# A change to a kernel

A Trainium2 kernel in raw Bass. Each change is traced through the code before it is run; then its result is given, and at the end why.

## The inputs

The reference program's inputs, by name, type and shape:

~~~text
x: float32 [3125, 256]
src: int32 [50000]
dst: int32 [50000]
L0_gnn_W: float32 [256, 256]
L0_gnn_att_src: float32 [4, 64]
L0_gnn_att_dst: float32 [4, 64]
L0_gnn_bias: float32 [256]
L0_mix_Wqkv: float32 [768, 256]
L0_mix_bqkv: float32 [768]
L0_mix_Wproj: float32 [256, 256]
L0_mix_bproj: float32 [256]
L0_mix_temperature: float32 [1, 8, 1, 1]
L0_ffn_Wg: float32 [8, 256]
L0_ffn_bg: float32 [8]
L0_ffn_W1: float32 [8, 1024, 256]
L0_ffn_b1: float32 [8, 1024]
L0_ffn_W2: float32 [8, 256, 1024]
L0_ffn_b2: float32 [8, 256]
~~~

## The kernel

This version passes the check below. Parts that the changes do not touch are left out, as marked.

~~~python
from contextlib import ExitStack, contextmanager
import concourse.bass as bass
from concourse import mybir
F32 = mybir.dt.float32
I32 = mybir.dt.int32
U32 = mybir.dt.uint32
BF16 = mybir.dt.bfloat16
U8 = mybir.dt.uint8
ALU = mybir.AluOpType
ACT = mybir.ActivationFunctionType
X = mybir.AxisListType.X
ds = bass.ds
P = 128
N = 3125
D = 256
E = 50000
GH, GD = 4, 64
MH, MD = 8, 32
NE, HID = 8, 1024
NT = -(-N // P)
TAIL = N - (NT - 1) * P
NP = NT * P
KD = D // P
HC = HID // P
AH = 2 * GH
SQ = MD // 2
QC = P // MD
NQC = SQ // QC
BW = 512
NBK = -(-NP // BW)
RQ = NBK * KD
ZR = RQ * NQC
# ... lines 33 to 35 left out
NG = EPAD // GE
NS = NG + NT - 1
TE = GE // P
NSP = 2 * P
SB = 2
NBT = NS // SB
# ... lines 42 to 48 stand in the diff
BIG = 1e30
TOPK = 2
JB = 4
NJ = (TOPK * N + NE * (P - 1)) // P
NJ += NJ % 2
EPS_LN = 1e-5
# ... lines 55 to 59 left out
        self.eng, self.sem, self.n, self.i, self.per, self.k = eng, sem, 0, None, 0, 0
# ... lines 61 to 78 left out
def skewed(loop, n, w, parts):
    far = max(lag for _, lag in parts)
    def turn(i, q):
        for part, lag in parts:
            d = (q - lag) // w
            if isinstance(i, int):
                t = i * w + q - lag
                if 0 <= t < n:
                    part(t, t % w, t // w)
            else:
                part(i * w + (q - lag), (q - lag) % w, i + d if d else i)
# ... lines 90 to 99 left out
def gps_layer(nc, x, src, dst, wcat, wgt, att_src, att_dst, gbias, bqkv, wpt, bproj, temp,
# ... lines 101 to 104 left out
    def sem(name):
        return ctx.enter_context(nc.semaphore(name))
    def dram(name, shape, dt=F32):
        return nc.dram_tensor(name, shape, dt, kind="Internal").ap()
    def ap(t, off, pairs):
        return bass.AP(t.tensor, t.offset + off, pairs)
    def rows(t, n, w, off=0):
        return ap(t, off, [[0, n], [1, w]])
    with ctx:
        XW = 6
        XC = -(-NT // XW)
        LW = 5
        LC = NT // LW
        assert LC * LW == NT
        h_d = dram("h_d", [NP, D])
# ... lines 120 to 131 left out
        arena = sb("arena", [P, AW + GW])
        res = sb("res", [P, NT, D])
        acc = sb("acc", [P, NT * ACOL])
        identf = sb("identf", [P, P])
# ... lines 136 to 138 left out
        iota_f = sb("iota_f", [P, P])
        iota_p = sb("iota_p", [P, 1])
        nas = sb("nas", [P, NT, AH])
        small = sb("small", [P, 612])
        A = arena[:, :]
        G = arena[:, AW:AW + GW]
        C = acc[:, :]
        S = small[:, :]
        def view(base, off, words, pat=None, **kw):
            v = base[:, off:off + words]
            return v.rearrange(pat, **kw) if pat else v
        AP0 = KD * NP
        W0 = AP0 + 11008
        RG0 = W0 + 2304
        OH0 = RG0 + NBUF * SB * TE * ACOL
# ... lines 154 to 204 left out
        assert o <= W0, o
        sk = [sb(f"sk{g}", [P, 1]) for g in range(KD)]
        sv = [sb(f"sv{g}", [P, 1]) for g in range(KD)]
# ... lines 208 to 214 stand in the diff
        NL = NS // LS
        dlb = [view(b_, o_, 1280).bitcast(BF16) for b_, o_ in
               ((A, DL0), (A, DL0 + 1280), (C, 0), (C, 2744), (A, RG0), (A, RG0 + 1280), (A, RG0 + 2560), (A, RG0 + 3840))]
        dl_of = [m if m < 4 else (4, 5, 6, 7, 0, 1)[(m - 4) % 6] for m in range(NL)]
        dl_use = [dl_of[:m].count(dl_of[m]) for m in range(NL)]
        assert NL * LS == NS and LS * GE // 2 == 1280 and 4 * 1280 <= (NBUF - 2) * SB * TE * ACOL
        w1_s = view(A, 0, NE * KD * HID, "p (e k n) -> p e k n", e=NE, k=KD)
        w2_s = view(A, NE * KD * HID, NE * HC * D, "p (e c n) -> p e c n", e=NE, c=HC)
# ... lines 223 to 229 stand in the diff
        rsd = view(A, G20 + 225, NT)
# ... lines 231 to 275 left out
        assert o <= RG0 + (NBUF - 2) * SB * TE * ACOL and LB * (NM // 2 + NM // 4) <= 9408
        QO = AP0 + 9408
        pd0 = view(A, QO, NQC * P)
# ... lines 279 to 286 stand in the diff
        scot = view(A, WM0 + EP * GH, EP * GH, "p (e h) -> p e h", h=GH)
# ... lines 288 to 308 left out
        tsrc = view(tables, 0, NS * TE).bitcast(I32)
# ... lines 310 to 317 left out
        ps = ctx.enter_context(nc.psum_tensor("ps", [P, 8, 512], F32))
# ... lines 319 to 326 left out
        S_A = S_T + 4
# ... lines 328 to 333 stand in the diff
        HALF = NL // 2 * LS * TE
# ... lines 335 to 349 left out
        def width(b):
# ... lines 351 to 356 stand in the diff
        v_step, a_step, g_step, p_step = sem("vector_steps"), sem("scalar_steps"), sem("gpsimd_steps"), sem("tensor_steps")
# ... lines 358 to 363 left out
        s_xn = sem("normalized_tiles")
# ... lines 365 to 368 left out
        s_prv = sem("qkv_psum_read")
# ... lines 370 to 382 left out
        s_scd = sem("score_rows_stored")
        s_scl = sem("edge_scores_loaded")
# ... lines 385 to 404 left out
        s_mor = sem("mix_added")
# ... lines 406 to 414 left out
        s_bres = sem("bias_rows_loaded")
# ... lines 416 to 424 left out
        s_gg = [sem(f"rows_gathered{u}") for u in range(NBUF)]
# ... lines 426 to 431 left out
        s_agg = sem("messages_summed")
        s_accd = sem("sums_added")
# ... lines 434 to 440 stand in the diff
        s_var2 = sem("variances2_ready")
        s_sd2 = sem("deviations2_ready")
        s_shf = sem("shifts_ready")
        s_xn2 = sem("tokens_normalized")
        s_gt = sem("tokens_transposed")
        s_gtc = sem("tokens_transposed_in_sbuf")
        s_gs = sem("gate_scores")
        s_gw = sem("gate_weights_loaded")
# ... lines 449 to 453 left out
        s_xst = sem("normalized_rows_stored")
# ... lines 455 to 461 stand in the diff
        s_w1c = sem("first_weights_copied")
# ... lines 463 to 479 left out
        s_sct = sem("scores_by_edge")
# ... lines 481 to 487 stand in the diff
        o = 0
# ... lines 489 to 499 left out
        iota_e, cnt_e, ntl, endj, basej = (word(NE) for _ in range(5))
# ... lines 501 to 503 left out
        rowval = word(1)
        shift2 = word(NT)
        wait_w = word(NT)
        mv2 = word(2 * NT, pat="p (t s) -> p t s", s=2)
# ... lines 508 to 514 left out
        NH = NT * GH
        has, mlog, slog, mtop, den, f1, f2 = (tail(NH, "p (t h) -> p t h", h=GH) for _ in range(7))
        dlog = tail(2 * NH, "p (w t h) -> p w t h", w=2, h=GH)
        dexp = tail(2 * NH, "p (w t h) -> p w t h", w=2, h=GH)
        hall = qT
        stats2 = view(G, 800, NT * 6, "p (t s) -> p t s", s=6)
        NX = NT * NE
        bgb = tail(NE)
        wg_s = tail(KD * NE, "p (k e) -> p k e", k=KD)
        gsc = tail(NX, "p (t e) -> p t e", e=NE)
        top = tail(NX, "p (t e) -> p t e", e=NE)
        topi = tail(NX, "p (t e) -> p t e", e=NE).bitcast(U32)
# ... lines 527 to 532 left out
        zeros_e = tail(32)
# ... lines 534 to 541 left out
        g2T = [view(tables, u * D, D, "p (k n) -> p k n", k=KD) for u in range(2)]
        assert o <= GW, o
        wait_s = sb("deviations2", [P, NT])[:, :]
# ... lines 545 to 549 left out
        posi = [sb(f"posi{k}", [P, NT], I32) for k in range(2)]
# ... lines 551 to 557 stand in the diff
        xf = [view(C, 512 + u * D, D) for u in range(JB)] + [view(G, 1000 + NE * D + u * D, D) for u in range(XF - JB)]
        assert 1000 + NE * D + (XF - JB) * D <= GW and NJ % XF == 0
        HH = HID // 2
        EO = 512 + JB * D
# ... lines 562 to 567 left out
        def over(v, n):
            return ap(v, 0, [list(q) for q in v.ap] + [[0, n]])
        def under(v, n):
            q = [list(z) for z in v.ap]
            return ap(v, 0, [q[0], [0, n]] + q[1:])
# ... lines 573 to 575 left out
        def own_rows(c, g):
            return hall[:, g, c * LW * P:(c + 1) * LW * P].rearrange("p (t c) -> p t c", t=LW)
        def late(t, lag):
            return not isinstance(t, int) or t >= lag
        xt = x[0:(NT - 1) * P, :].rearrange("(t p) c -> p t c", p=P)
# ... lines 581 to 583 left out
        def _(sp):
# ... lines 585 to 642 left out
            def load_locals(m):
# ... lines 644 to 646 left out
                sp.dma_start(dlb[dl_of[m]], bass.AP(d.tensor, d.offset, [[0, P], [1, LS * GE]])).then_inc(s_dl[dl_of[m]], 16)
# ... lines 648 to 652 left out
            sp.wait_ge(s_scl, 16 * JB * 4 + 1)
# ... lines 654 to 657 left out
            sp.dma_start(xn_d[NP:NP + P, :], zrow).then_inc(s_zero, 16)
            sp.wait_ge(s_wl, 2)
            sp.dma_start(wpt_s, wpt).then_inc(s_wpt, 16)
# ... lines 661 to 697 stand in the diff
        @block.gpsimd
        def _(pool):
            st = Steps(pool, g_step)
            pool.memset(res[:, NT - 1, :], 0.0).then_inc(s_const, 1)
# ... lines 702 to 713 left out
            for s in range(QC):
# ... lines 715 to 720 left out
                             allow_small_or_imprecise_dtypes=True))
# ... lines 722 to 732 stand in the diff
                                            bass.IndirectOffsetOnAxis(gi[:, g:g + 1], 0)).then_inc(s_ga, 16)
# ... lines 734 to 738 left out
            for u in range(2):
                idx = bass.IndirectOffsetOnAxis(gs_i[:, u:u + 1], 0)
                pool.indirect_dma_start(sl_src[:, u, :], None, src_d, idx).then_inc(s_slg, 16)
# ... lines 742 to 781 stand in the diff
            def load_tokens(j):
                if j >= XF:
                    pool.wait_ge(s_ft, j - XF + 1)
                pool.indirect_dma_start(xf[j % XF], None, xn_d,
                                        bass.IndirectOffsetOnAxis(pidx[:, j:j + 1], 0)).then_inc(s_fx[j % XF], 16)
# ... lines 787 to 795 left out
            pool.wait_ge(s_res, 16 * (LC + 1))
# ... lines 797 to 802 left out
        def _(act):
            A_ = nc.scalar
# ... lines 805 to 809 left out
            for h in range(GH):
                q = GD * (h % 2)
# ... lines 812 to 819 stand in the diff
# ... lines 820 to 822 left out
            def keep_T(t, u):
                act.wait_ge(s_xt, t + 1)
                A_.copy(xT[:, :, t * P:(t + 1) * P], ps[:, u, 0:D].rearrange("p (k n) -> p k n", k=KD)).then_inc(s_xtc, 1)
            def rows_out(t):
                act.wait_ge(s_hp, t + 1)
                A_.copy(hrow[t], ps[:, 4 + t % 2, 0:HX]).then_inc(s_hrow, 1)
                act.copy(nas[:, t, :], ps[:, 4 + t % 2, D:HX]).then_inc(s_nas, 1)
            for t in range(NT + 1):
                if t < NT:
                    keep_T(t, t % XB)
                if t == 0:
                    act.wait_ge(s_wa, 1)
                    act.copy(wh_s[:, :, D:HX], ps[:, 7, 0:KD * AH].rearrange("p (k n) -> p k n", k=KD)).then_inc(s_wac, 1)
# ... lines 836 to 840 left out
            A_.copy(asr, nas[:, :, 0:GH]).then_inc(s_nas, 1)
# ... lines 842 to 849 left out
            for q in range(4):
                act.wait_ge(s_fq, FP * (q + 1))
                if q >= 2:
                    act.wait_ge(s_scd, 16 * (q - 1))
                act.copy(fst[q % 2], ps[:, 6 + q % 2, 0:EF]).then_inc(s_fe, 1)
            act.wait_ge(s_ga, 16 * EI)
# ... lines 856 to 870 stand in the diff
                        ins = A_.activation(v, v, ACT.Copy, scale=wm[:, m + k, h:h + 1])
# ... lines 872 to 876 left out
            def squares(t):
                u = t % 2
                act.wait_ge(s_prv, t + 1)
                if t:
                    act.wait_ge(s_ss, t)
                A_.activation(qksq, qk[u], ACT.Square).then_inc(s_sq, 1)
            def norms(t):
# ... lines 884 to 887 left out
                A_.activation(rn[u], ssq[u], ACT.Sqrt).then_inc(s_nrm, 1)
            def wrap(t):
                u = t % XE
                act.wait_ge(s_qn, t + 1)
                A_.copy(ext[u][:, :, 2 * MD + 1:EW], ext[u][:, :, MD + 1:MD + 1 + SQ]).then_inc(s_kx, 1)
# ... lines 893 to 969 left out
            def squares_of_sums(n):
# ... lines 971 to 978 left out
                if c == 1:
# ... lines 980 to 982 left out
                    A_.activation(z16[:, 0:w], ps[:, 5, 0:w], ACT.Square).then_inc(s_z16s, 1)
                if c == 2:
                    act.wait_ge(s_dn, r + 1)
# ... lines 986 to 1012 stand in the diff
            def tokens_T2(j, u, i):
                act.wait_ge(s_ft, j + 1)
                if late(j, 2):
                    act.wait_ge(s_f1, 2 * j - 2)
                A_.copy(xfT[u], ps[:, 7 * u, 0:D].rearrange("p (k n) -> p k n", k=KD)).then_inc(s_ftc, 1)
            def hidden(j, u, i):
# ... lines 1019 to 1021 left out
                for n_ in range(2):
                    act.wait_ge(s_f1, 2 * j + (1 + n_))
                    for c in range(n_ * HC // 2, (n_ + 1) * HC // 2):
                        last = A_.activation(hT[u][:, c, :], ps[:, 1 + 2 * u + n_, (c % 4) * P:(c % 4 + 1) * P], ACT.Relu,
                                             bias=b1_s[:, ds(ej * HC + c, 1)])
# ... lines 1027 to 1030 left out
        def _(pe):
            MM, TR = nc.tensor.matmul, nc.tensor.transpose
# ... lines 1033 to 1118 left out
            for i in range(NQ + 1):
# ... lines 1120 to 1123 left out
                if i == CHAIN // JB - 1:
                    pe.wait_ge(s_below, NT)
                    MM(ps[:, 5, 256:288], onesf[:, :], cnt, start=True, stop=True).then_inc(s_side, 1)
                if i in SIDE:
                    side(SIDE.index(i))
            pe.wait_ge(s_w, 16 * 4)
# ... lines 1130 to 1136 stand in the diff
                    if b:
                        pe.wait_ge(s_accd, SB * (b - 1) + s + 1)
                    for k in range(TE):
                        m = s * TE + k
                        last = MM(ps[:, 6 + s, 0:ACOL], oh[b % OB][:, m, :], gb[u][:, m, :],
                                  start=(k == 0), stop=(k == TE - 1))
                    last.then_inc(s_agg, 1)
# ... lines 1144 to 1147 left out
            def project(t):
                if t:
                    pe.wait_ge(s_prv, t)
# ... lines 1151 to 1317 left out
            def use(n):
# ... lines 1319 to 1329 left out
                    return
# ... lines 1331 to 1336 stand in the diff
                    pair_sums(n)
                if n:
                    use(n - 1)
                if n < ZR:
# ... lines 1341 to 1373 stand in the diff
            pe.wait_ge(s_sel, 3)
            MM(ps[0:1, 2, 0:P], ejc, identf[:, :], start=True, stop=True).then_inc(s_pre, 1)
            for k in range(TOPK):
                for t in range(NT):
                    if t in SLOT_AT:
                        pe.wait_ge(s_slots, len(SLOT_AT) * k + SLOT_AT.index(t) + 1)
                    n = P if t < NT - 1 else TAIL
                    last = MM(ps[:, 3, 0:2 * NJ], lo1[k][0:n, t, :], slotv[k][0:n, t, :, :].rearrange("p v j -> p (v j)"),
# ... lines 1382 to 1388 stand in the diff
                if late(j, 2):
                    pe.wait_ge(s_ftc, j - 1)
                for k in range(KD):
                    last = TR(ps[:, 7 * (u % 2), k * P:(k + 1) * P], xf[u][:, k * P:(k + 1) * P], identf[:, :])
# ... lines 1393 to 1415 left out
        def _(dve):
# ... lines 1417 to 1672 left out
            def accumulate(b, s, t=None):
                if t is None:
                    t = tile_of(b, s)
                dve.wait_ge(s_agg, b * SB + s + 1)
                if b or s:
                    dve.wait_ge(s_accd, b * SB + s)
                q = acc[:, ds(t * ACOL, ACOL)]
# ... lines 1680 to 1686 stand in the diff
                    if b >= OB:
                        dve.wait_ge(s_agg, SB * (b - OB + 1))
                    ins = V.tensor_tensor(oh[b % OB], under(iota_f[:, :], SB * TE), over(tdl[:, m:m + SB * TE], P), ALU.is_equal)
                    if b < whole:
                        ins.then_inc(s_msg, 1)
# ... lines 1692 to 1698 stand in the diff
                dve.wait_ge(s_scl, 16 * 4 * JB + 1)
                dve.wait_ge(s_dlst, 32)
                for h in range(GH):
                    ins = V.tensor_tensor_scan(fwd[:, :, h], fadd, sco[:, h, :], -BIG, ALU.add, ALU.max)
# ... lines 1703 to 1792 left out
# ... lines 1793 to 1799 stand in the diff
# ... lines 1800 to 1857 left out
            def inverses(r):
                w = width(r // KD)
                dve.wait_ge(s_rbc, r + 1)
                st(V.reciprocal(rbc[r % 2][:, 0:w], rbc[r % 2][:, 0:w]))
# ... lines 1862 to 1956 stand in the diff
            for k in range(TOPK):
                ins = V.tensor_tensor(msk[k], under(iota_e, NT), over(ti[:, :, k], NE), ALU.is_equal)
# ... lines 1959 to 1963 left out
            dve.wait_ge(s_fine, 2)
# ... lines 1965 to 2021 left out
            def results(j, u, i):
# ... lines 2023 to 2029 left out
# ... lines 2030 to 2036 stand in the diff
# ... lines 2037 to 2064 left out
~~~

## The check

Each version is built for the chip and then run in the instruction-level simulator with its race detector on. The run must end, and the outputs must be finite and agree with the reference within bounds. A version can fail by a data race, a semaphore race, a deadlock, NaN or inf, wrong values, a read of memory that it has not written, or a refusal by the build. The simulator fills memory that was never written with NaN and refuses most reads of bytes that still belong to an earlier tile.

## Change 1, to the kernel above

~~~diff
--- before.py
+++ after.py
@@ -42,7 +42,8 @@
 NBUF, OB = 8, 3
 KA = 2
 CN, CD = 2, 1
-EN, ED = 27, 28
+EN, ED = 3, 2
+EB, GO = 6, 5
 assert NS % SB == 0 and NG * GE == EPAD
 ACOL = D + 2 * GH
 PAD_DST = 4096
@@ -208,7 +209,15 @@
         pairf = sb("pairf", [P, NQC, P])
         pair16 = sb("pair16", [P, P])
         nodes = sb("nodes", [P, 1])
-        gb = [view(A, RG0 + u * SB * TE * ACOL, SB * TE * ACOL, "p (k c) -> p k c", c=ACOL) for u in range(NBUF)]
+        GBW = SB * TE * ACOL
+        resf = res[:, :, :].rearrange("p t c -> p (t c)")
+        gb = [view(A, RG0 + u * GBW, GBW, "p (k c) -> p k c", c=ACOL) for u in range(NBUF)]
+        gb += [view(resf, u * GBW, GBW, "p (k c) -> p k c", c=ACOL) for u in range(EB)]
+        assert EB * GBW <= NT * D
+        OWN = LW * D
+        own4 = [view(A, RG0 + g * LW * P, LW * P, "p (t c) -> p t c", t=LW) for g in range(KD)]
+        brow = [view(A, W0 + u * D, D) for u in range(2)]
+        g2P = [view(A, W0 + 2 * D + u * 2 * D, 2 * D) for u in range(2)]
         oh = [view(A, OH0 + u * SB * TE * P, SB * TE * P, "p (k v) -> p k v", v=P) for u in range(OB)]
         wm = view(A, WM0, NS * TE * AH, "p (m c) -> p m c", c=AH)
         LS = 10
@@ -223,7 +232,7 @@
         W2 = NE * KD * HID
         WEND = W2 + NE * HC * D
         W1P = 4
-        assert KD * NP % W1P == 0 and (RG0 - KD * NP) % W1P == 0 and (WEND - RG0) % W1P == 0
+        assert KD * NP % W1P == 0 and (RG0 - KD * NP) % W1P == 0 and (WEND - RG0 - OWN) % W1P == 0
         stats = view(A, G20, NT * 6, "p (t s) -> p t s", s=6)
         mv = view(A, G20 + 150, NT * 2, "p (t s) -> p t s", s=2)
         rstd = view(A, G20 + 200, NT)
@@ -279,8 +288,6 @@
         pd1 = view(A, QO + 512, NQC * P)
         pdm = view(A, QO + 1024, NQC * P)
         zrow = view(A, OH0, D)
-        bres_s = view(A, OH0 + 260, D)
-        bres2 = view(A, OH0 + 516, D)
         pde = view(A, OH0 + 772, MD)
         pdf = view(A, OH0 + 804, 3 * MD)
         sco = view(A, WM0, EP * GH, "p (h e) -> p h e", h=GH)
@@ -328,6 +335,23 @@
         S_END = S_A + ZR + 1
         whole = (S_T - S_EDGE) * CN // CD
         early = whole + S_A - S_T
+        S_X = -(-(NBT - early) * ED // EN)
+        OWN_AT = (S_X + 2, S_X + 5, S_X + 9, S_X + 13)
+        ADD_AT = (S_X + 6, S_X + 10, S_X + 14, S_X + 18)
+        TURN_AT = tuple(S_X + 10 + 4 * c + k for c in range(3) for k in range(3))
+        BEST_AT = (S_X + 14, S_X + 18)
+        UNITS = [(c * LW + 2 * k, min(c * LW + 2 * k + 2, (c + 1) * LW)) for c in range(3) for k in range(3)]
+        PAIRS = len(UNITS)
+        UNITS += [(t, t + 1) for t in range(3 * LW, NT)]
+        assert LC == 5 and TURN_AT[-1] == ZR and UNITS[PAIRS - 1][1] == 3 * LW
+        def units(c):
+            return 3 * (c + 1) if c < 3 else PAIRS + (c - 2) * LW
+        def turn_bank(u):
+            return 6 if u < PAIRS or u % 2 == 0 else 5
+        def buf(b):
+            return NBUF + b if b < EB else (b - EB + GO) % NBUF
+        def turn(b):
+            return (b - EB) // NBUF
         KW = MD + SQ
         kwin = ps[:, 5, 0:MH * KW].rearrange("p (h c) -> p h c", c=KW)
         LOC_A, LOC_B, LOC_C, LOC_D, LOC_E = 2, 3, 4, 5, 8
@@ -351,6 +375,8 @@
             return min(BW, NP - b * BW)
         s_const = sem("constants_ready")
         s_x = [sem(f"node_rows_loaded{c}") for c in range(XC)]
+        s_hl = s_x
+        HL_BASE = 32
         s_w = sem("projection_weights_loaded")
         s_asr = sem("source_scores_stored")
         s_attd = sem("att_loaded")
@@ -434,7 +460,9 @@
         s_w1 = sem("expert_weights_loaded")
         s_w2 = sem("late_expert_weights_loaded")
         s_own = sem("own_messages")
-        s_hl = sem("own_rows_loaded")
+        s_o4 = sem("last_own_rows_loaded")
+        s_ge = sem("first_rows_gathered")
+        s_gr = sem("gate_scores_read")
         s_att2 = sem("own_messages_added")
         s_fin = sem("final_factors")
         s_fine = sem("final_weights")
@@ -455,7 +483,7 @@
         s_slots = sem("slot_onehots")
         s_perm = sem("slot_words_summed")
         s_fx = s_gg
-        FX_BASE = [16 * SB * TE * len(range(u, NBT, NBUF)) for u in range(NBUF)]
+        FX_BASE = [16 * SB * TE * sum(buf(b) == u for b in range(EB, NBT)) for u in range(NBUF)]
         assert NBUF == 2 * JB
         s_ft = sem("expert_tokens_transposed")
         s_ftc = sem("expert_tokens_in_sbuf")
@@ -481,7 +509,6 @@
         s_slw = sem("slot_values_placed")
         s_dpu = sem("local_onehots_used")
         s_wc = sem("weight_columns_placed")
-        s_bias = sem("biases_added")
         s_side = sem("side_products")
         s_sided = sem("side_products_read")
         s_rbc = sem("denominators_in_sbuf")
@@ -551,7 +578,6 @@
         b1_s = sb("b1_s", [P, NE * HC])
         xn2 = view(C, 0, NT * D, "p (t c) -> p t c", t=NT)
         lo1 = [view(C, k * NT * P, NT * P, "p (t r) -> p t r", t=NT) for k in range(2)]
-        resf = res[:, :, :].rearrange("p t c -> p (t c)")
         slotv = [resf[:, k * NT * 2 * NJ:(k + 1) * NT * 2 * NJ].rearrange("p (t v j) -> p t v j", t=NT, v=2) for k in range(2)]
         xfT = [view(C, u * D, D, "p (k n) -> p k n", k=KD) for u in range(2)]
         XF = 2 * JB
@@ -661,37 +687,55 @@
             sp.dma_start(bgb, rows(bg, P, NE)).then_inc(s_gw, 16)
             sp.dma_start(wg_s, wg).then_inc(s_gw, 16)
             sp.dma_start(b1_s[:, :], b1).then_inc(s_w2, 16)
+            sp.wait_ge(s_agg, SB * EB)
+            for c in range(XC - 1):
+                a, b = c * XW, (c + 1) * XW
+                sp.dma_start(res[:, a:b, :], xt[:, a:b, :]).then_inc(s_x[c], 16)
+            sp.dma_start(res[0:TAIL, NT - 1, :], x[(NT - 1) * P:N, :]).then_inc(s_x[XC - 1], 16)
+            sp.wait_ge(s_prv, NT)
+            sp.dma_start(brow[0], rows(gbias, P, D)).then_inc(s_bres, 16)
+            sp.dma_start(brow[1], rows(bproj, P, D)).then_inc(s_bres, 16)
             sp.wait_ge(s_hst, 16 * NT)
-            for b in range(NBK):
+            def load_own(b):
                 sp.wait_ge(s_tq, KD * (b + 1))
                 sp.wait_ge(s_y, KD * (b + 1))
                 for g in range(KD):
                     n = width(b) // P
                     sp.dma_start(hall[:, g, b * BW:b * BW + width(b)].rearrange("p (t c) -> p t c", t=n),
-                                 ap(h_d, b * BW * D + g * P, [[D, P], [P * D, n], [1, P]])).then_inc(s_hl, 16)
+                                 ap(h_d, b * BW * D + g * P, [[D, P], [P * D, n], [1, P]])).then_inc(s_hl[b], 16)
             def load_weights(a, z, parts):
                 n = (z - a) // parts
                 for i in range(parts):
                     q = slice(a + i * n, a + (i + 1) * n)
                     sp.dma_start(arena[:, q], w12[:, q]).then_inc(s_w1, 16)
-            sp.wait_ge(s_mor, NT)
-            load_weights(KD * NP, RG0, W1P)
-            sp.wait_ge(s_accd, NS)
-            load_weights(RG0, WEND, W1P)
             def store_normalized(c):
                 sp.wait_ge(s_xn2, (c + 1) * LW)
                 sp.dma_start(xn_d[c * LW * P:(c + 1) * LW * P, :].rearrange("(t p) c -> p t c", p=P),
                              xn2[:, c * LW:(c + 1) * LW, :]).then_inc(s_xst, 16)
-            for c in range(LC):
+            def store_rows(c):
                 sp.wait_ge(s_att2, c + 1)
                 a, b = c * LW, min((c + 1) * LW, NT - 1)
                 sp.dma_start(ot[:, a:b, :], res[:, a:b, :]).then_inc(s_res, 16)
                 if c == LC - 1:
                     sp.dma_start(out[(NT - 1) * P:N, :], res[0:TAIL, NT - 1, :]).then_inc(s_res, 16)
+            for b in range(4):
+                load_own(b)
+            sp.wait_ge(s_accd, NS)
+            for g in range(KD):
+                sp.dma_start(own4[g], ap(h_d, (LC - 1) * LW * P * D + g * P, [[D, P], [P * D, LW], [1, P]])).then_inc(s_o4, 16)
+            load_own(4)
+            load_weights(RG0 + OWN, WEND, W1P)
+            for c in range(LC - 1):
+                store_rows(c)
                 if c:
                     store_normalized(c - 1)
+            sp.wait_ge(s_mor, NT)
+            load_weights(KD * NP, RG0, W1P)
+            store_rows(LC - 1)
+            store_normalized(LC - 2)
             store_normalized(LC - 1)
             load_weights(0, KD * NP, W1P)
+            load_weights(RG0, RG0 + OWN, 1)
             sp.wait_ge(s_pos, 1)
             sp.dma_start(b2_s, ap(b2, 0, [[0, P], [D, NE], [1, D]])).then_inc(s_w2, 16)
             sp.wait_ge(s_res, 16 * (LC + 1))
@@ -722,11 +766,6 @@
                 pool.iota(pde[q], pattern=[[1, MD]], base=0, channel_multiplier=-1,
                           allow_small_or_imprecise_dtypes=True).then_inc(s_pair, 1)
                 pool.wait_ge(s_pair, s + 1)
-            pool.wait_ge(s_bres, 16 * 2)
-            st(pool.tensor_tensor(bres_s, bres_s, bres2, ALU.add))
-            for t in range(NT):
-                pool.wait_ge(s_xn, t + 1)
-                pool.tensor_tensor(res[:, t, :], res[:, t, :], bres_s, ALU.add).then_inc(s_bias, 1)
             def gather_scores(a, z):
                 for g in range(a, z):
                     pool.indirect_dma_start(gat[:, g, :], None, asr_d,
@@ -742,40 +781,36 @@
                 pool.indirect_dma_start(sl_dst[:, u, :], None, dst_d, idx).then_inc(s_slg, 16)
             gather_scores(EG, EI)
             pool.wait_ge(s_hst, 16 * NT)
-            pool.wait_ge(s_scd, 16 * 4)
             pool.wait_ge(s_sided, 7)
+            pool.wait_ge(s_xn, NT)
             def gather(b):
-                u = b % NBUF
-                if b >= NBUF:
+                u = buf(b)
+                if b >= EB + NBUF:
                     pool.wait_ge(s_agg, SB * (b - NBUF + 1))
                 for k in range(SB * TE):
                     j = b * SB * TE + k
                     pool.indirect_dma_start(gb[u][:, k, 0:D], None, h_d,
-                                            bass.IndirectOffsetOnAxis(tsrc[:, j:j + 1], 0)).then_inc(s_gg[u], 16)
+                                            bass.IndirectOffsetOnAxis(tsrc[:, j:j + 1], 0)).then_inc(s_ge if b < EB else s_gg[u], 16)
+            for b in range(EB - 2):
+                gather(b)
+            pool.wait_ge(s_scd, 16 * 4)
             pool.wait_ge(s_sh, 1)
             pool.wait_ge(s_mxd, 16)
             for u in range(2):
                 idx = bass.IndirectOffsetOnAxis(gs_i[:, u:u + 1], 0)
                 pool.indirect_dma_start(sl_sco[:, u].rearrange("p w c -> p (w c)"), None, scr_d, idx).then_inc(s_slg, 16)
+            for b in range(EB - 2, EB):
+                gather(b)
             pool.wait_ge(s_slg, 16 * 6)
             pool.wait_ge(s_mxd, 32)
             for u in range(2):
                 idx = bass.IndirectOffsetOnAxis(gs_i[:, u:u + 1], 0)
                 pool.indirect_dma_start(sl_max[:, u].rearrange("p w c -> p (w c)"), None, max_d, idx).then_inc(s_slg, 16)
+            pool.wait_ge(s_scl, 16 * 4 * JB + 1)
+            gather(EB)
             pool.wait_ge(s_dpu, NL)
-            for b in range(NBT):
+            for b in range(EB + 1, NBT):
                 gather(b)
-            pool.wait_ge(s_fin, 2)
-            pool.wait_ge(s_hl, 16 * KD * NBK)
-            for c in range(1, LC):
-                for g in range(KD):
-                    v = own_rows(c, g).rearrange("p t (h c) -> p t h c", c=GD)
-                    ins = pool.tensor_tensor(v, v, over(f2[:, c * LW:(c + 1) * LW, 2 * g:2 * g + 2], GD), ALU.mult)
-                st(ins)
-                for g in range(KD):
-                    v = own_rows(c, g)
-                    ins = pool.tensor_tensor(v, v, res[:, c * LW:(c + 1) * LW, g * P:(g + 1) * P], ALU.add)
-                ins.then_inc(s_own, 1)
             pool.wait_ge(s_zero, 16)
             pool.wait_ge(s_xst, 16 * LC)
             pool.wait_ge(s_tok, 1)
@@ -812,8 +847,6 @@
                 for w, a in ((0, att_src), (GH, att_dst)):
                     act.dma_start(att_s[q:q + GD, h // 2, w + h:w + h + 1],
                                   a[h:h + 1, :].rearrange("a c -> c a")).then_inc(s_attd, 16)
-            act.dma_start(bres_s, rows(gbias, P, D)).then_inc(s_bres, 16)
-            act.dma_start(bres2, rows(bproj, P, D)).then_inc(s_bres, 16)
             def deviations(c):
                 act.wait_ge(s_var, c + 1)
                 A_.activation(rsd[:, XW * c:min(XW * c + XW, NT)], rstd[:, XW * c:min(XW * c + XW, NT)], ACT.Sqrt)\
@@ -856,15 +889,18 @@
             act.wait_ge(s_hst, 16 * NT)
             A_.copy(sco[:, :, EF:EP], gat.rearrange("p g h -> p h g")).then_inc(s_scl, 1)
             def weight_columns(b):
-                u = b % NBUF
-                if b >= NBUF:
+                u = buf(b)
+                if b >= EB + NBUF:
                     act.wait_ge(s_agg, SB * (b - NBUF + 1))
                 m = b * SB * TE
                 A_.copy(gb[u][:, :, D:ACOL], wm[:, m:m + SB * TE, :])
             def scaled_messages(b):
-                u = b % NBUF
+                u = buf(b)
                 m = b * SB * TE
-                act.wait_ge(s_gg[u], 16 * SB * TE * (b // NBUF + 1))
+                if b < EB:
+                    act.wait_ge(s_ge, 16 * SB * TE * EB)
+                else:
+                    act.wait_ge(s_gg[u], 16 * SB * TE * (turn(b) + 1))
                 for k in range(0 if b < whole else KA, SB * TE):
                     for h in range(GH):
                         v = gb[u][:, k, h * GD:(h + 1) * GD]
@@ -986,27 +1022,58 @@
                     if r >= 2:
                         act.wait_ge(s_yT, r - 1)
                     A_.activation(rbc[r % 2][:, 0:w], ps[:, 5, 0:w], ACT.Identity, bias=nodes[:, 0:1]).then_inc(s_rbc, 1)
+            def tokens_T(u):
+                a, z = UNITS[u]
+                w = (z - a) * D
+                act.wait_ge(s_gt, u + 1)
+                if u >= 2:
+                    act.wait_ge(s_gs, u - 1)
+                if u < PAIRS:
+                    o_ = g2P[u % 2][:, 0:w]
+                else:
+                    o_ = g2T[u % 2].rearrange("p k n -> p (k n)")
+                A_.copy(o_, ps[:, turn_bank(u), 0:w]).then_inc(s_gtc, 1)
+            def own_scaled():
+                act.wait_ge(s_fin, 2)
+                act.wait_ge(s_o4, 16 * KD)
+                for t in range(LW):
+                    for h in range(GH):
+                        v = own4[h // 2][:, t, h % 2 * GD:(h % 2 + 1) * GD]
+                        last = A_.activation(v, v, ACT.Copy, scale=f2[:, (LC - 1) * LW + t, h:h + 1])
+                last.then_inc(s_own, 1)
+            def deviations2(c):
+                act.wait_ge(s_var2, c + 1)
+                A_.activation(wait_s[:, c * LW:(c + 1) * LW], wait_w[:, c * LW:(c + 1) * LW], ACT.Sqrt).then_inc(s_sd2, 1)
+            def normalized2(t):
+                A_.activation(xn2[:, t, :], res[:, t, :], ACT.Identity, bias=shift2[:, t:t + 1],
+                              scale=wait_w[:, t:t + 1]).then_inc(s_xn2, 1)
             for n in range(ZR + 1):
                 if n < ZR:
                     squares_of_sums(n)
                 edge_columns(edges(S_A + n))
-            act.wait_ge(s_fin, 1)
-            A_.activation(dexp, dlog, ACT.Exp).then_inc(s_fine, 1)
-            def tokens_T(t, u, i):
-                act.wait_ge(s_gt, t + 1)
-                if late(t, 2):
-                    act.wait_ge(s_gs, t - 1)
-                A_.copy(g2T[u], ps[:, 5 + u, 0:D].rearrange("p (k n) -> p k n", k=KD)).then_inc(s_gtc, 1)
-            for c in range(LC):
-                act.wait_ge(s_var2, c + 1)
-                A_.activation(wait_s[:, c * LW:(c + 1) * LW], wait_w[:, c * LW:(c + 1) * LW], ACT.Sqrt).then_inc(s_sd2, 1)
+                if n == S_X + 1:
+                    act.wait_ge(s_fin, 1)
+                    A_.activation(dexp, dlog, ACT.Exp).then_inc(s_fine, 1)
+                if n in TURN_AT:
+                    tokens_T(TURN_AT.index(n))
+                if n - 1 in ADD_AT:
+                    deviations2(ADD_AT.index(n - 1))
+                if n - 3 in ADD_AT:
+                    c = ADD_AT.index(n - 3)
+                    act.wait_ge(s_shf, c + 1)
+                    for t in range(c * LW, (c + 1) * LW):
+                        normalized2(t)
+                if n == OWN_AT[-1]:
+                    own_scaled()
+            for c in range(LC - 2, LC):
+                if c == LC - 1:
+                    deviations2(c)
                 act.wait_ge(s_shf, c + 1)
                 for t in range(c * LW, (c + 1) * LW + 1):
                     if t < (c + 1) * LW:
-                        A_.activation(xn2[:, t, :], res[:, t, :], ACT.Identity, bias=shift2[:, t:t + 1],
-                                      scale=wait_w[:, t:t + 1]).then_inc(s_xn2, 1)
+                        normalized2(t)
                     if t > c * LW:
-                        tokens_T(t - 1, (t - 1) % 2, (t - 1) // 2)
+                        tokens_T(PAIRS + t - 1 - 3 * LW)
             act.wait_ge(s_sel, 1)
             A_.activation(eexp[:, :], egap[:, :], ACT.Exp).then_inc(s_fine, 1)
             act.wait_ge(s_w2, 32)
@@ -1130,7 +1197,7 @@
             pe.wait_ge(s_fm, P)
             pe.wait_ge(s_sided, 7)
             def aggregate(b):
-                u = b % NBUF
+                u = buf(b)
                 pe.wait_ge(s_msg, b + 1)
                 pe.wait_ge(s_wc, b + 1)
                 for s in range(SB):
@@ -1331,6 +1398,38 @@
                 MM(ps[:, 4, 0:w], lin[g], qT[:, g, b * BW:b * BW + w], start=False, stop=False, skip_group_check=True)
                 pe.wait_ge(s_z16s, r + 1)
                 MM(ps[:, 4, 0:w], cf16[g], z16[:, 0:w], start=False, stop=True, skip_group_check=True).then_inc(s_y, 1)
+            def tokens_T(u):
+                a, z = UNITS[u]
+                pe.wait_ge(s_xn2, z)
+                if u == 0:
+                    pe.wait_ge(s_accd, NS)
+                    pe.wait_ge(s_gw, 32)
+                elif u < PAIRS:
+                    pe.wait_ge(s_gtc, u)
+                elif u == PAIRS:
+                    pe.wait_ge(s_mor, NT)
+                else:
+                    pe.wait_ge(s_gtc, u - 1)
+                for t in range(a, z):
+                    for k in range(KD):
+                        o_ = (t - a) * D + k * P
+                        last = TR(ps[:, turn_bank(u), o_:o_ + P], xn2[:, t, k * P:(k + 1) * P], identf[:, :])
+                last.then_inc(s_gt, 1)
+            def gate(u):
+                a, z = UNITS[u]
+                c = a // LW
+                pe.wait_ge(s_gtc, u + 1)
+                if 0 < u < PAIRS and u % 3 == 0:
+                    pe.wait_ge(s_gr, c)
+                for t in range(a, z):
+                    if u < PAIRS:
+                        v = g2P[u % 2][:, (t - a) * D:(t - a + 1) * D].rearrange("p (k n) -> p k n", k=KD)
+                    else:
+                        v = g2T[u % 2]
+                    for k in range(KD):
+                        last = MM(ps[:, 7 if c < 3 else c, t * NE:(t + 1) * NE], v[:, k, :], wg_s[:, k, :],
+                                  start=(k == 0), stop=(k == KD - 1))
+                last.then_inc(s_gs, 1)
             for n in range(ZR + 1):
                 r, c = n // NQC, n % NQC
                 if n < ZR:
@@ -1341,33 +1440,26 @@
                     if c < 3:
                         (gram_products, half_shifts, denominators)[c](r)
                 edge_sums(edges(S_A + n))
+                if n == S_X:
+                    aggregate(NBT - 1)
                 if n < ZR and c >= 2 and r >= KD:
                     pe.wait_ge(s_rbc, r + 1)
                     pe.wait_ge(s_mor, mixed(r, c - 2))
                     mix_out(mixed(r, c - 2))
-            aggregate(NBT - 1)
+                if n - 1 in TURN_AT:
+                    gate(TURN_AT.index(n - 1))
+                if n in TURN_AT:
+                    tokens_T(TURN_AT.index(n))
             for m in range(mixed(RQ, 0), NT):
                 pe.wait_ge(s_mor, m)
                 pe.wait_ge(s_rbc, RQ)
                 mix_out(m)
-            pe.wait_ge(s_gw, 32)
-            def tokens_T(t, u, i):
-                pe.wait_ge(s_xn2, t + 1)
-                if late(t, 2):
-                    pe.wait_ge(s_gtc, t - 1)
-                for k in range(KD):
-                    last = TR(ps[:, 5 + u, k * P:(k + 1) * P], xn2[:, t, k * P:(k + 1) * P], identf[:, :])
-                last.then_inc(s_gt, 1)
-            def gate(t, u, i):
-                pe.wait_ge(s_gtc, t + 1)
-                for k in range(KD):
-                    last = MM(ps[:, t // LW, t % LW * NE:(t % LW + 1) * NE], g2T[u][:, k, :], wg_s[:, k, :], start=(k == 0), stop=(k == KD - 1))
-                last.then_inc(s_gs, 1)
-            for t in range(NT + 1):
-                if t < NT:
-                    tokens_T(t, t % 2, t // 2)
-                if t:
-                    gate(t - 1, (t - 1) % 2, 0)
+            gate(PAIRS - 1)
+            for u in range(PAIRS, len(UNITS) + 1):
+                if u < len(UNITS):
+                    tokens_T(u)
+                if u > PAIRS:
+                    gate(u - 1)
             pe.wait_ge(s_sel, 2)
             MM(ps[:, 0, 0:NX], lower[:, :], msum.rearrange("p t e -> p (t e)"), start=True, stop=True)
             MM(ps[:, 1, 0:NX], onesf[:, :], msum.rearrange("p t e -> p (t e)"), start=True, stop=True).then_inc(s_pre, 1)
@@ -1382,7 +1474,7 @@
                               start=(k == 0 and t == 0), stop=(k == TOPK - 1 and t == NT - 1))
             last.then_inc(s_perm, 1)
             pe.wait_ge(s_ej, 1)
-            pe.wait_ge(s_w1, 16 * 3 * W1P)
+            pe.wait_ge(s_w1, 16 * (3 * W1P + 1))
             pe.wait_ge(s_w2, 32)
             def tokens_T2(j, u, i):
                 pe.wait_ge(s_fx[u], 16 * i + (16 + FX_BASE[u]))
@@ -1680,7 +1772,7 @@
                 V.tensor_tensor(q, q, ps[:, 6 + s, 0:ACOL], ALU.add).then_inc(s_accd, 1)
             def edge_batches(batches, t=None):
                 for b in batches:
-                    u = b % NBUF
+                    u = buf(b)
                     m = b * SB * TE
                     if b >= 2:
                         accumulate(b - 2, 0, t)
@@ -1692,7 +1784,7 @@
                     if b >= 2:
                         accumulate(b - 2, 1)
                     if b >= whole:
-                        dve.wait_ge(s_gg[u], 16 * SB * TE * (b // NBUF + 1))
+                        dve.wait_ge(s_gg[u], 16 * SB * TE * (turn(b) + 1))
                         v = gb[u][:, 0:KA, 0:D].rearrange("p k (h c) -> p k h c", c=GD)
                         V.tensor_tensor(v, v, over(wm[:, m:m + KA, 0:GH], GD), ALU.mult).then_inc(s_msg, 1)
             def edge_maxima():
@@ -1793,7 +1885,6 @@
             V.memset(flag, 0.0).then_inc(s_accz, 1)
             dve.wait_ge(s_accz, 3)
             dve.wait_ge(s_zero, 16)
-            dve.wait_ge(s_bias, NT)
             for step in range(S_EDGE, S_T):
                 t = step
                 if 0 <= t - 2 < NT:
@@ -1862,95 +1953,127 @@
             def add_mixed(m):
                 dve.wait_ge(s_mo, m + 1)
                 V.tensor_tensor(res[:, m, :], res[:, m, :], ps[:, 5, 0:D], ALU.add).then_inc(s_mor, 1)
+            accv = acc[:, :].rearrange("p (t c) -> p t c", c=ACOL)
+            eden, emax = accv[:, :, D:D + GH], accv[:, :, D + GH:ACOL]
+            a_s = nas[:, :, 0:GH]
+            def residual_biases(c):
+                if c < 0:
+                    dve.wait_ge(s_bres, 32)
+                    st(V.tensor_tensor(brow[0], brow[0], brow[1], ALU.add))
+                    return
+                if c == 0:
+                    for u in range(XC):
+                        dve.wait_ge(s_x[u], 32)
+                q = slice(c * LW, (c + 1) * LW)
+                st(V.tensor_tensor(res[:, q, :], res[:, q, :], under(brow[0], LW), ALU.add))
+            def logits2():
+                dve.wait_ge(s_accd, NS)
+                V.tensor_scalar(has, eden, 0.0, None, ALU.is_gt)
+                V.tensor_tensor(mlog, emax, a_d, ALU.add)
+                st(V.tensor_tensor(slog, a_s, a_d, ALU.add))
+                V.scalar_tensor_tensor(f1, mlog, 0.2, mlog, ALU.mult, ALU.max)
+                V.scalar_tensor_tensor(f2, slog, 0.2, slog, ALU.mult, ALU.max)
+                st(V.tensor_scalar(has, has, -1.0, BIG, ALU.add, ALU.mult))
+                st(V.tensor_tensor(f1, f1, has, ALU.add))
+                st(V.tensor_tensor(mtop, f1, f2, ALU.max))
+                V.tensor_tensor(dlog[:, 0], f1, mtop, ALU.subtract)
+                V.tensor_tensor(dlog[:, 1], f2, mtop, ALU.subtract).then_inc(s_fin, 1)
+            def factors():
+                dve.wait_ge(s_fine, 1)
+                st(V.tensor_tensor(den, eden, dexp[:, 0], ALU.mult))
+                st(V.tensor_tensor(den, den, dexp[:, 1], ALU.add))
+                st(V.reciprocal(den, den))
+                V.tensor_tensor(f1, dexp[:, 0], den, ALU.mult)
+                V.tensor_tensor(f2, dexp[:, 1], den, ALU.mult).then_inc(s_fin, 1)
+                dve.wait_ge(s_fin, 2)
+                V.tensor_copy(iota_e, iota_f[:, 0:NE])
+                V.memset(zeros_e, 0.0)
+                st(V.tensor_scalar(rowval, iota_p[:, :], float(TAIL), None, ALU.is_lt))
+            def own_sums(c):
+                q = slice(c * LW, (c + 1) * LW)
+                v = accv[:, q, 0:D].rearrange("p t (h c) -> p t h c", h=GH)
+                if c < LC - 1:
+                    for b in range(((c + 1) * LW - 1) // (BW // P) + 1):
+                        dve.wait_ge(s_hl[b], HL_BASE + 16 * KD)
+                    own = [own_rows(c, g) for g in range(KD)]
+                    for g in range(KD):
+                        w = own[g].rearrange("p t (h c) -> p t h c", c=GD)
+                        V.tensor_tensor(w, w, over(f2[:, q, 2 * g:2 * g + 2], GD), ALU.mult)
+                else:
+                    dve.wait_ge(s_own, 1)
+                    own = own4
+                st(V.tensor_tensor(v, v, over(f1[:, q, :], GD), ALU.mult))
+                for g in range(KD):
+                    w = accv[:, q, g * P:(g + 1) * P]
+                    ins = V.tensor_tensor(w, w, own[g], ALU.add)
+                st(ins)
+            def rows2(c):
+                q = slice(c * LW, (c + 1) * LW)
+                dve.wait_ge(s_mor, (c + 1) * LW)
+                V.tensor_tensor(res[:, q, :], res[:, q, :], accv[:, q, 0:D], ALU.add).then_inc(s_att2, 1)
+                dve.wait_ge(s_att2, c + 1)
+                for t in range(c * LW, (c + 1) * LW):
+                    ins = V.bn_stats(stats2[:, t, :], res[:, t, :])
+                st(ins)
+                for t in range(c * LW, (c + 1) * LW):
+                    ins = V.bn_aggr(mv2[:, t, :], stats2[:, t, :])
+                st(ins)
+                V.tensor_scalar(wait_w[:, q], mv2[:, q, 1], EPS_LN, None, ALU.add).then_inc(s_var2, 1)
+            def scales(c):
+                q = slice(c * LW, (c + 1) * LW)
+                dve.wait_ge(s_sd2, c + 1)
+                st(V.reciprocal(wait_w[:, q], wait_s[:, q]))
+                V.scalar_tensor_tensor(shift2[:, q], mv2[:, q, 0], -1.0, wait_w[:, q], ALU.mult, ALU.mult).then_inc(s_shf, 1)
+            def best(c):
+                q = slice(c * LW, (c + 1) * LW)
+                dve.wait_ge(s_gs, units(c))
+                V.tensor_tensor(gsc[:, q, :], ps[:, 7 if c < 3 else c, c * LW * NE:(c + 1) * LW * NE].rearrange("p (t e) -> p t e", e=NE),
+                                under(bgb, LW), ALU.add).then_inc(s_gr, 1)
+                dve.wait_ge(s_gr, c + 1)
+                for t in range(c * LW, (c + 1) * LW):
+                    ins = V.max(top[:, t, :], gsc[:, t, :])
+                st(ins)
+                for t in range(c * LW, (c + 1) * LW):
+                    ins = V.max_index(topi[:, t, :], top[:, t, :], gsc[:, t, :])
+                st(ins)
             for n in range(ZR + 1):
                 r, c = n // NQC, n % NQC
                 edge_batches(edges(S_A + n))
+                if n == S_X:
+                    for b in range(NBT - 2, NBT):
+                        for s in range(SB):
+                            accumulate(b, s)
                 if c == 0 and r < RQ:
                     gram_terms(r)
                 if c == 0 and r:
                     quotients(r - 1)
                 if c == 3:
                     inverses(r)
+                if 1 <= n <= LC + 1:
+                    residual_biases(n - 2)
                 if n < ZR and c >= 2 and r >= KD:
                     add_mixed(mixed(r, c - 2))
-            for s in range(SB):
-                accumulate(NBT - 2, s)
-            for s in range(SB):
-                accumulate(NBT - 1, s)
+                if n == S_X:
+                    logits2()
+                if n == S_X + 1:
+                    factors()
+                if n - 2 in ADD_AT:
+                    scales(ADD_AT.index(n - 2))
+                if n in OWN_AT:
+                    own_sums(OWN_AT.index(n))
+                if n in ADD_AT:
+                    rows2(ADD_AT.index(n))
+                if n in BEST_AT:
+                    if n == BEST_AT[0]:
+                        dve.wait_ge(s_gw, 32)
+                    best(BEST_AT.index(n))
             for m in range(mixed(RQ, 0), NT):
                 add_mixed(m)
-            dve.wait_ge(s_accd, NS)
-            dve.wait_ge(s_agg, NS)
-            accv = acc[:, :].rearrange("p (t c) -> p t c", c=ACOL)
-            eden, emax = accv[:, :, D:D + GH], accv[:, :, D + GH:ACOL]
-            a_s = nas[:, :, 0:GH]
-            V.tensor_scalar(has, eden, 0.0, None, ALU.is_gt)
-            V.tensor_tensor(mlog, emax, a_d, ALU.add)
-            st(V.tensor_tensor(slog, a_s, a_d, ALU.add))
-            V.scalar_tensor_tensor(f1, mlog, 0.2, mlog, ALU.mult, ALU.max)
-            V.scalar_tensor_tensor(f2, slog, 0.2, slog, ALU.mult, ALU.max)
-            st(V.tensor_scalar(has, has, -1.0, BIG, ALU.add, ALU.mult))
-            st(V.tensor_tensor(f1, f1, has, ALU.add))
-            st(V.tensor_tensor(mtop, f1, f2, ALU.max))
-            V.tensor_tensor(dlog[:, 0], f1, mtop, ALU.subtract)
-            V.tensor_tensor(dlog[:, 1], f2, mtop, ALU.subtract).then_inc(s_fin, 1)
-            dve.wait_ge(s_fine, 1)
-            st(V.tensor_tensor(den, eden, dexp[:, 0], ALU.mult))
-            st(V.tensor_tensor(den, den, dexp[:, 1], ALU.add))
-            st(V.reciprocal(den, den))
-            V.tensor_tensor(f1, dexp[:, 0], den, ALU.mult)
-            V.tensor_tensor(f2, dexp[:, 1], den, ALU.mult).then_inc(s_fin, 1)
-            dve.wait_ge(s_fin, 2)
-            V.tensor_copy(iota_e, iota_f[:, 0:NE])
-            st(V.memset(zeros_e, 0.0))
-            V.tensor_scalar(rowval, iota_p[:, :], float(TAIL), None, ALU.is_lt)
-            dve.wait_ge(s_gw, 32)
-            def best(c):
-                q = slice(c * LW, (c + 1) * LW)
-                dve.wait_ge(s_gs, (c + 1) * LW)
-                st(V.tensor_tensor(gsc[:, q, :], ps[:, c, 0:LW * NE].rearrange("p (t e) -> p t e", e=NE),
-                                   under(bgb, LW), ALU.add))
-                for t in range(c * LW, (c + 1) * LW):
-                    ins = V.max(top[:, t, :], gsc[:, t, :])
-                st(ins)
-                for t in range(c * LW, (c + 1) * LW):
-                    ins = V.max_index(topi[:, t, :], top[:, t, :], gsc[:, t, :])
-                st(ins)
-            def scales(c):
-                q = slice(c * LW, (c + 1) * LW)
-                dve.wait_ge(s_sd2, c + 1)
-                st(V.reciprocal(wait_w[:, q], wait_s[:, q]))
-                V.scalar_tensor_tensor(shift2[:, q], mv2[:, q, 0], -1.0, wait_w[:, q], ALU.mult, ALU.mult).then_inc(s_shf, 1)
-            dve.wait_ge(s_hl, 16 * KD * NBK)
-            for c in range(LC + 1):
-                if c < LC:
-                    q = slice(c * LW, (c + 1) * LW)
-                    v = accv[:, q, 0:D].rearrange("p t (h c) -> p t h c", h=GH)
-                    if c == 0:
-                        for g in range(KD):
-                            w = own_rows(c, g).rearrange("p t (h c) -> p t h c", c=GD)
-                            V.tensor_tensor(w, w, over(f2[:, q, 2 * g:2 * g + 2], GD), ALU.mult)
-                    st(V.tensor_tensor(v, v, over(f1[:, q, :], GD), ALU.mult))
-                    if c == 0:
-                        st(V.tensor_tensor(accv[:, q, 0:D], accv[:, q, 0:D], res[:, q, :], ALU.add))
-                    else:
-                        scales(c - 1)
-                        dve.wait_ge(s_own, c)
-                    for g in range(KD):
-                        ins = V.tensor_tensor(res[:, q, g * P:(g + 1) * P], accv[:, q, g * P:(g + 1) * P], own_rows(c, g), ALU.add)
-                    ins.then_inc(s_att2, 1)
-                    dve.wait_ge(s_att2, c + 1)
-                    for t in range(c * LW, (c + 1) * LW):
-                        ins = V.bn_stats(stats2[:, t, :], res[:, t, :])
-                    st(ins)
-                    for t in range(c * LW, (c + 1) * LW):
-                        ins = V.bn_aggr(mv2[:, t, :], stats2[:, t, :])
-                    st(ins)
-                    V.tensor_scalar(wait_w[:, q], mv2[:, q, 1], EPS_LN, None, ALU.add).then_inc(s_var2, 1)
-                else:
-                    scales(c - 1)
-                if c >= 2:
-                    best(c - 2)
+            own_sums(LC - 1)
+            rows2(LC - 1)
+            best(LC - 3)
+            scales(LC - 1)
+            best(LC - 2)
             best(LC - 1)
             V.tensor_tensor(egap[:, :], top[:, :, 1], top[:, :, 0], ALU.subtract).then_inc(s_sel, 1)
             st(V.tensor_copy(ti, topi[:, :, 0:2]))
@@ -2030,7 +2153,7 @@
                 dve.wait_ge(s_f2c, j + 1)
                 V.tensor_scalar(ys[v], ys[v], pprob[:, ds(j, 1)], None, ALU.mult).then_inc(s_fw, 1)
             dve.wait_ge(s_ej, 1)
-            dve.wait_ge(s_w1, 16 * 3 * W1P)
+            dve.wait_ge(s_w1, 16 * (3 * W1P + 1))
             turns(NJ, JB, 0, (first_weights, 0), (results, 2))
 def kernel(**inputs):
     import numpy as np
~~~

### Trace

1. The diff in order.
   - EN/ED become 3/2; EB=6 and GO=5 are new.
   - `gb` gains six views of `resf`; `own4`, `brow`, `g2P` are arena views; `bres_s`/`bres2` go.
   - S_X, OWN_AT, ADD_AT, TURN_AT, BEST_AT, UNITS, `buf`, `turn` are added.
   - Semaphores: `s_hl = s_x`; `s_o4`, `s_ge`, `s_gr` new; `s_bias` gone; FX_BASE recounted.
   - SP: `res` reloaded, `brow` loaded, weight loads reordered.
   - Pool: bias adds and own-row work removed, six early batches gathered into `res`.
   - ACT, PE, DVE: own rows, LayerNorm and gate for chunks 0 to 2 move inside the ZR loop; PSUM banks 5, 6, 7 serve the turns.

2. Constants. NT=25, TAIL=53, NP=3200, KD=2, NBK=7, SQ=16, QC=4, NQC=4, RQ=14, ZR=56. `LS * GE // 2 == 1280` with LS=10 gives GE=256, TE=2; ACOL=264, GBW=1056. AP0=6400, W0=17408, RG0=19712. `TURN_AT[-1] == ZR` gives S_X=36. So OWN_AT=38,41,45,49; ADD_AT=42,46,50,54; TURN_AT=46,47,48,50,51,52,54,55,56; BEST_AT=50,54.

3. Gathers into `res`. 6*1056=6336 ≤ 6400. Do the first LayerNorm's reads end first? `pool.wait_ge(s_xn, NT)` stands before the first gather, and the old code added biases in place on that same signal. The reload waits `s_agg, SB * EB` = 12, so the matmuls of batches 0 to 5 have completed. Buffer 5 covers 5280 to 6336, hence part of tile 24; only rows 0 to 52 are reloaded. Rows 53 to 127 keep finite scaled messages. Only `res[0:TAIL, NT - 1, :]` reaches `out`, and the slot matmul takes `0:n` with n=TAIL. Finite leftovers, no fault found.

4. Buffer rotation. b=6 takes 5, b=8 takes 7, b=9 takes 0, b=13 takes 4, b=14 takes 5 again. `gather(14)` waits s_agg ≥ 2*7=14, batches 0 to 6, and b=6 was the previous user. `turn(6)`=0, `turn(14)`=1, so the s_gg thresholds are 64 and 128. The six early ones share `s_ge`, awaited at its total, 16*4*6=384. FX_BASE counts `buf(b) == u` from EB on. Closed. `gather(6)` runs before `s_dpu`: `dlb` ends at RG0+5120, buffer 5 starts at RG0+5280. Other views reaching RG0+6336, and the load of `tsrc`, are in omitted lines.

5. `s_x` reused for own rows. Each s_x[c] takes the initial load (the printed base of 32 implies 16), the reload 16, then two loads of 16: HL_BASE+32=64. Could own loads meet the wait of 32 in `residual_biases(0)`? That wait is at DVE n=2. `load_own(0)` needs s_y ≥ 2, thus y for r=1 in bank 4, and DVE `quotients(0)` runs only at n=4. The y reuse guard is omitted, but no printed line shows an early load. Five chunks fit XC=5; tiles 20 to 24 come through `own4`.

6. Timing of own sums. `own_sums(0)` at 38 needs blocks 0 and 1; (1) at 41 blocks to 2; (2) at 45 blocks to 3; (3) at 49 blocks to 4, all with s_y ≤ 10. `rows2(0)` at 42 needs s_mor 5. Two tiles per r from r=2 put tile 16 there at n=42, and 23 sums at n=54 where 20 are needed. No cycle on this path.

7. `xn2` over `acc`. Chunk c of xn2 ends at word 1280(c+1); acc chunk c+1 starts at 1320(c+1). `normalized2` waits `s_shf`, after `rows2(c)` consumed chunk c. Whole-array reads of eden and emax ended at n=36 and 37. Closed.

8. PSUM for the turns. Units 0 to 8 use bank 6: u=0 waits `s_accd, NS`, each next waits `s_gtc, u`. Unit 9 uses bank 5 after `s_mor, NT`; unit 10 uses bank 6 after s_gtc 9. Scores of chunks 0 to 2 go to bank 7; `gate(3)` waits s_gr 1, `gate(6)` waits s_gr 2. `best(0)` at DVE n=50 needs gate(2), at PE n=49; `best(1)` at n=54 needs gate(5), at PE n=53. No deadlock and no bank collision here.

9. `g2P` storage. `view(A, W0 + 2 * D + u * 2 * D, 2 * D)` puts g2P[0] at 17920 to 18432 and g2P[1] at 18432 to 18944. `load_weights(KD * NP, RG0, W1P)` covers 6400 to 19712 in four parts of 3328; the fourth, 16384 to 19712, covers both. Which wait keeps this DMA behind the last use of g2P?
   - SP first passes store_rows(0..3) (s_att2 ≥ 4, DVE n=54) and store_normalized(0..2) (s_xn2 ≥ 15, ACT n=53). Its last gate is `sp.wait_ge(s_mor, NT)`.
   - The last user is unit 8, tiles (14,15), in g2P[0]. PE at n=56 runs gate(7) and then `tokens_T(8)`. Next comes `mix_out(m)` for the final m, and only then `gate(PAIRS - 1)`.
   - ACT copies unit 8 at n=56 after `s_gt, u + 1` = 9 and s_gs 7.

10. Does s_mor=25 imply that the copy and gate(8) are over? `add_mixed(24)` waits s_mo 25, raised by a mix_out that PE issues before gate(8). PE's own waits before it are s_mor and s_rbc. On DVE the latest awaited gate signal is `best(1)`, s_gs 6; at n=56 `scales(3)` waits s_sd2 4, from ACT n=55, before ACT's unit 8 copy. Nothing on the way to s_mor=25 needs s_gtc=9 or s_gs=9. A hidden wait in `mix_out` could not need gate(8), which follows it on PE.

11. So after s_mor=25 SP may write 17920 onward while ACT still writes g2P[0] and PE reads it in gate(8). The Trainium skill's overview states that engines run in parallel and synchronize only through semaphores, and its DMA page makes completion semaphores the ordering an author has. The earlier placing had the same s_mor wait, but there the token copies were `g2T` in `tables`, outside this range. The conflict is new.

12. Remaining places. `load_weights(RG0 + OWN, WEND, ...)` now follows `s_accd, NS` without s_mor; which mixing buffers lie above RG0 is in omitted lines. `own4` at RG0 to RG0+1280 is overwritten only after store_normalized(4). The weight count is 4+4+4+1=13 DMAs, matching `3 * W1P + 1`. `brow` is last read at DVE n=6, before any s_mor=25.

13. Weighing. Rotation, thresholds, acc/xn2 overlap and PSUM reuse close. The step 10 pair stays open on every schedule: the expert-weight DMA into W0+512 against ACT's copy of unit 8 and PE's gate(8). A detector of unordered accesses should report it before any value is compared. The forecast is a data race in SBUF.

Verdict before the run: it fails with a data race (chance of passing: 8 in 100).

### Result

The version failed with a data race.

~~~text
RaceCondition: Single-core race (core 0)
WRITE(arena) without proper synchronization with prior op READ(arena) which is PE instruction #2963, but this WRITE is only synchronized with PE instructions through #2962. The current op is SDMA packets on HWDGE queue of SP (qSPDynamicHW) engines 0,1,2,3,4,5,6,7,8,9,10,11,12,13,14,15 (#158 on engine 0).
Prior Instruction I-10021 :  PE Matmult wait:S[tokens_transposed_in_sbuf]>=9 out=[dt.float32@ps_set+3696:[[4096, 128], [1, 8]]] in=[dt.float32@arena_set+33908:[[36164, 128], [1, 8]], dt.float32@arena_set+17920:[[36164, 128], [1, 128]]] start_tensor_calc=True stop_tensor_calc=False tile_size=(128, 128) tile_position=(0, 0) 
Current Instruction I-305 :  SP DMACopy out=[dt.float32@arena_set+16384:[[36164, 128], [1, 3328]]] in=[dt.float32@in_w12_set+16384:[[32768, 128], [1, 3328]]] queue=qSPDynamicHW mode=Copy oob_is_err=True cce_op=AluOpType.bypass single_packet=False ant_dge_precooked=True  update:S[expert_weights_loaded]+=16
~~~

## Trying a fix

Steps 9 to 11 found it. The prior PE Matmult, waiting for count 9, is gate(8) reading g2P[0] at 17920; the current DMA at 16384 is the fourth weight part. The load needs gate(8)'s completion, `s_gs` at PAIRS, which also covers ACT's copy.

~~~diff
--- before.py
+++ after.py
@@ -731,4 +731,5 @@
                     store_normalized(c - 1)
             sp.wait_ge(s_mor, NT)
+            sp.wait_ge(s_gs, PAIRS)
             load_weights(KD * NP, RG0, W1P)
             store_rows(LC - 1)
~~~

Count 9 of `s_gs` comes from gate(8), the last reader of g2P, and gate(8) itself waits for ACT's ninth copy, so both uses precede the load. Neither needs a later SP transfer, so no cycle appears; later increments follow gate(8) on PE. The remaining risk is a fault hidden behind this one, in the last chunks or the reordered weight loads, whose buffers are partly left out. A pass is likely. Chance of passing: 83 in 100.

The patched version passed the check.

The run confirms that the added wait closes the reported conflict and that no further fault shows in the simulator; the patched version was not run on a chip. The patch cures the fault: the awaited count follows gate(8)'s reads and, through them, ACT's copy. It orders more than the fault needs: the first three parts, 6400 to 16384, lie below `g2P` yet also wait, and so do the SP transfers issued after the load.

## Why change 1 failed

The deciding rule comes from the Trainium skill's architecture page: engines synchronize only through semaphores, and unsynced concurrent access to the same memory is a real hazard. The code supplies no such order, so on a chip gate(8) could take weights for tokens, or ACT's copy could land on weights already loaded; whether either happens depends on timing, and the version was not run on a chip.

The trace in hindsight. The forecast was right, by the right cause. Steps 9 and 10 decided it: g2P inside the fourth weight DMA, and s_mor reaching 25 without `gate(PAIRS - 1)`.

Two slips. Step 1 puts the whole gate for chunks 0 to 2 inside the ZR loop, but `gate(PAIRS - 1)` and `best(LC - 3)` stand after it; step 9 places that gate correctly. Step 9 says "tiles (14,15)". `UNITS[8]` is the half-open range (14, 15), so tile 14 alone, as the message's output word 3696 = 7*512 + 14*8 confirms.

The message names only the PE read. ACT's copy, also named in steps 11 and 13, is unordered too by the printed waits; the patched version orders it.

Steps 3 to 8 and 12 raised no other fault, and the patched version supports that under the simulator. Steps 4, 5 and 12 left parts to omitted lines (other views reaching RG0 + 6336, the y reuse guard, mixing buffers above RG0); the simulator pass reports nothing there.

To carry over. When a scratch buffer moves into a region that a later bulk DMA overwrites, list the buffer's last read and last write on each engine and check that the DMA's waits, directly or through other waits, order it after all of them. A signal raised by work issued just before one of them does not.
